# A change to a kernel

A Trainium2 kernel in raw Bass. Each change is traced through the code before it is run; then its result is given, and at the end why.

## The inputs

From the reference program:

~~~python
kernel_name = 'mk_adj_ffn_d1_adj_r2_02df37'
~~~

The reference program's inputs, by name, type and shape:

~~~text
x: float32 [128, 128, 256]
adj: float32 [128, 128, 128]
L0_gnn_Wv: float32 [256, 256]
L0_gnn_bv: float32 [256]
L0_gnn_aw: float32 [512, 1]
L0_gnn_ab: float32 [1]
L0_gnn_Wk: float32 [3, 256, 256]
L0_gnn_bk: float32 [3, 256]
L0_ffn_switch_w: float32 [16, 256]
L0_ffn_switch_b: float32 [16]
L0_ffn_expert_w: float32 [16, 256, 256]
L0_ffn_expert_b: float32 [16, 256]
~~~

## The kernel

This version passes the check below. Parts that the changes do not touch are left out, as marked.

~~~python
from contextlib import ExitStack
import concourse.bass as bass
from concourse import mybir
P = 128
ALU = mybir.AluOpType
ACT = mybir.ActivationFunctionType
F32 = mybir.dt.float32
F32R = mybir.dt.float32r
BF16 = mybir.dt.bfloat16
U32 = mybir.dt.uint32
I32 = mybir.dt.int32
AX_X = mybir.AxisListType.X
EPS = 1e-5
ROW_EPS = 1e-12
SLOPE = 0.2
CAPACITY_FACTOR = 1.2
BODY = 16
G = 4
FILL_AT = 1
NOWHERE = 1.0e6
LAG_X1 = 2
LAG_XFT = 3
LAG_ROUTE = 7
LAG_OUT = 10
LEAD_STATS = 7
LEAD_X0 = 2
LEAD_XT = 1
FIRST_STEP = 4
LAG_TILE = 16
REST = 2
def graph_then_experts(nc, x, adj, WvT, bv, aw, ab, Wk, bk, swT, sb_, ewT, eb, out):
    B, N, D = x.shape
    KT = D // P
    E = swT.shape[1]
    TOK = B * N
    CAP = int(CAPACITY_FACTOR * TOK / E)
    TILES = P * E
    TOP = E * CAP + E - 1
    ROWS = E * (P + CAP)
    TILE_U = E * P
    ROW = D + 4
    NMR, RSTD, PROB, TOKEN = D, D + 1, D + 2, D + 3
    NV = 4
    W0C = D + NV
    PASSES = B // BODY
    RB, RI, RY = 4, 8, 8
    EPP = 2
    NB = BODY // G
    NG = B // G
    WOVEN = B + 1 - FIRST_STEP * G - LAG_TILE
    STEPPED = (NG - FIRST_STEP) * G
    LASTS = 2 * E - 1
    NT = STEPPED + LASTS
    assert N == P and Wk.shape[0] == 3 and B % BODY == 0 and G == 4
    rowbuf = nc.dram_tensor("rowbuf", [ROWS, ROW], F32, kind="Internal").ap()
    parts = nc.dram_tensor("parts", [2, E, D], F32R, kind="Internal").ap()
    with ExitStack() as ctx:
        def sb(name, shape, dt=F32):
            return ctx.enter_context(nc.sbuf_tensor(name, shape, dt))
        def psum(name):
            return ctx.enter_context(nc.psum_tensor(name, [P, 512], F32))
        def sem(name):
            return ctx.enter_context(nc.semaphore(name))
        ps_z0 = [psum("ps_z0a"), psum("ps_z0b")]
        ps_z12 = [psum("ps_z12a"), psum("ps_z12b")]
# ... lines 66 to 109 left out
        ain = sb("ain", [P, BODY, N])
        rows = sb("rows", [P, BODY, ROW])
        rin = sb("rin", [P, RI, ROW])
        od = sb("od", [P, 2 * G, D])
# ... lines 114 to 150 left out
        far = sb("far", [P, G])
        idx = sb("idx", [P, 2 * G], U32)
        pr = sb("pr", [P, G])
        oa = sb("oa", [P, 2, G])
# ... lines 155 to 190 left out
        d_fill = sem("d_fill")
        d_scat = [sem(f"d_scat{q}") for q in range(NB)]
        d_out = [sem(f"d_out{q}") for q in range(2)]
        s_fill = sem("s_fill")
# ... lines 195 to 239 left out
        s_pos = sem("s_pos")
        s_slot = sem("s_slot")
        s_tok = sem("s_tok")
        s_odw = sem("s_odw")
        s_ewh = sem("s_ewh")
# ... lines 245 to 256 left out
        RO1, RO2 = 4, 8
        block = ctx.enter_context(nc.Block())
        def phase_a(eng, slot_fn, first, last):
            def run(it, lo, hi):
                for k in range(lo, hi):
                    slot_fn(it, k)
            run(0, first, BODY)
            for it in range(1, PASSES - 1):
                run(it, 0, BODY)
            run(PASSES - 1, 0, BODY + last)
        def valid(it, rel):
            return not isinstance(it, int) or 0 <= it * BODY + rel < B
        def ge(eng, s, value):
            if not isinstance(value, int) or value > 0:
                eng.wait_ge(s, value)
        def alone(eng):
            eng.sem_inc(s_passed, 1)
        def bat(it, rel):
            return it * NB + rel // G
        def xr(i):
            return 2 + i % 2 if i < WOVEN else i % RB
        def before_in(i):
            return max((j for j in range(max(0, i - RB), i) if xr(j) == xr(i)), default=-1)
        def step_of(i):
            return min(i // G, STEPPED // G) + 1
        def woven(it, k):
            i = it * BODY + k - FIRST_STEP * G - LAG_TILE
            return i if 0 <= i < WOVEN else None
        def tailed(it, k):
            i = it * BODY + k - (B + 1 + REST) + WOVEN
            return i if i >= WOVEN else None
        fill = rin[:, RI - 1, :]
        ewh_f = ewh[:].rearrange("p e t f -> p (e t f)")
        ewl_f = ewl[:].rearrange("p e t f -> p (e t f)")
        ewr_f = ewr[:].rearrange("p e t f -> p (e t f)")
        EW = KT * D
        def piece_at(it, k):
            m = it * BODY + k - 1
            return m if 0 <= m < E * KT else None
        def piece(w, m):
            return w[:, m * D:(m + 1) * D]
        def staged(m):
            return ewr_f[:, m % (EPP * KT) * D:(m % (EPP * KT) + 1) * D]
        @block.sync
        def _(sp):
            xd = x.rearrange("(c g) n d -> c n g d", g=G)
            ad = adj.rearrange("(c g) n m -> c n g m", g=G)
            outd = out.rearrange("(c g) n d -> c n g d", g=G)
            def load(c, q):
                sp.dma_start(xin[:, q * G:(q + 1) * G, :], xd[c]).then_inc(d_x[q], 16)
                sp.dma_start(ain[:, q * G:(q + 1) * G, :], ad[c]).then_inc(d_a[q], 16)
            def load_expert(e):
                if e >= EPP:
                    sp.wait_ge(s_ewl, (e - EPP + 1) * KT)
                sp.dma_start(ewr[:, e % EPP], ewT[e].rearrange("(t p) f -> p t f", p=P)).then_inc(d_ew[e % EPP], 16)
            sp.dma_start(xin[:, 0:G, :], xd[0]).then_inc(d_x[0], 16)
            sp.dma_start(wvt, WvT.rearrange("(t p) d -> p t d", p=P)).then_inc(d_v, 16)
            sp.dma_start(awt[:], aw.rearrange("p (h t) -> p h t", h=2)).then_inc(d_v, 16)
            sp.dma_start(bvt[:], bv).then_inc(d_v, 16)
            sp.dma_start(abt[:], ab.rearrange("(a o) -> a o", a=1).to_broadcast([P, 1])).then_inc(d_v, 16)
            for r in range(2):
                sp.dma_start(bkr[r:r + 1, :, :], bk.rearrange("(a k) d -> a k d", a=1)).then_inc(d_w, 16)
            for kt in range(KT):
                ks = slice(kt * P, (kt + 1) * P)
                sp.dma_start(w12r[:, kt, 0:D], Wk[2, ks, :]).then_inc(d_w, 16)
                sp.dma_start(w12r[:, kt, D:2 * D], Wk[1, ks, :]).then_inc(d_w, 16)
                sp.dma_start(w0r[:, kt, 0:D], Wk[0, ks, :]).then_inc(d_w, 16)
            sp.dma_start(xin[:, G:2 * G, :], xd[1]).then_inc(d_x[1], 16)
            sp.dma_start(ain[:, 0:G, :], ad[0]).then_inc(d_a[0], 16)
            sp.dma_start(swb[:], sb_.rearrange("(a o) -> a o", a=1).to_broadcast([P, E])).then_inc(d_w, 16)
            sp.dma_start(sw[:], swT.rearrange("(t p) e -> p t e", p=P)).then_inc(d_w, 16)
            sp.dma_start(ain[:, G:2 * G, :], ad[1]).then_inc(d_a[1], 16)
            sp.dma_start(ebr[:], eb).then_inc(d_eb, 16)
            sp.wait_ge(s_vc, KT + 4)
            sp.dma_start(bkh[1:2, :].bitcast(F32), bkl[0:1, :].bitcast(F32)).then_inc(d_bkh, 16)
# ... lines 332 to 342 left out
            def store(c):
                sp.wait_ge(s_odw, (c + 1) * G)
                par = c % 2
                sp.dma_start(outd[c], od[:, par * G:(par + 1) * G, :]).then_inc(d_out[par], 16)
            def load_tile(i):
                if i >= RI:
                    sp.wait_ge(b_fin, i - RI + 1)
                first = sp.value_load(tab_row[0:1, i:i + 1], min_val=0, max_val=TOP)
                sp.dma_start(rin[:, i % RI, :], rowbuf[bass.ds(first, P, E), :]).then_inc(d_row[i % RI], 16)
            def load_step(c):
                sp.wait_ge(d_scat[c % NB], 16 * G * (c // NB + 1))
                if c == FIRST_STEP:
                    sp.wait_ge(d_fill, 16)
                if c >= FIRST_STEP:
                    sp.wait_ge(s_tab, c - FIRST_STEP + 1)
                    for i in range((c - FIRST_STEP) * G, (c - FIRST_STEP + 1) * G):
                        load_tile(i)
# ... lines 360 to 381 left out
        def _(pool):
            pool.memset(fill, 0.0).then_inc(s_pc, 1)
            pool.wait_ge(s_pc, 1)
            pool.memset(rin[:, RI - 1, TOKEN:ROW], NOWHERE).then_inc(s_fill, 1)
            pool.memset(onesf[:], 1.0).then_inc(s_pc, 1)
            pool.memset(steps_bf[:], float(E)).then_inc(s_pc, 1)
            pool.memset(mhalf[:], -0.5).then_inc(s_pc, 1)
            pool.memset(cvec[:], 0.0).then_inc(s_pc, 1)
            pool.memset(w0r[:, :, D:W0C], 0.0).then_inc(s_pc, 1)
            pool.memset(two_ones[:].bitcast(F32), 0.0).then_inc(s_pc, 1)
            pool.memset(bkh[:].bitcast(F32), 0.0).then_inc(s_pc, 1)
            pool.wait_ge(s_pc, 8)
            pool.memset(two_ones[0:2, :].bitcast(F32), 1.0).then_inc(s_pc, 1)
            pool.affine_select(ident[:], onesf[:], pattern=[[1, P]], compare_op=ALU.is_equal, fill=0.0,
                               base=0, channel_multiplier=-1).then_inc(s_pc, 1)
            pool.affine_select(before_bf[:], steps_bf[:], pattern=[[1, P]], compare_op=ALU.is_gt, fill=0.0,
                               base=0, channel_multiplier=-1).then_inc(s_pc, 1)
            pool.iota(rev[:], pattern=[[0, G], [-1, E]], base=E, channel_multiplier=0,
                      allow_small_or_imprecise_dtypes=True).then_inc(s_pc, 1)
            pool.iota(pos[:, 1, G * E:(G + 1) * E], pattern=[[1, E]], base=0, channel_multiplier=0,
                      allow_small_or_imprecise_dtypes=True).then_inc(s_pc, 1)
            pool.iota(rows[:, 0:G, TOKEN], pattern=[[P, G]], base=0, channel_multiplier=1,
                      allow_small_or_imprecise_dtypes=True).then_inc(s_tok, 1)
            def slot_fn(it, k):
                g = k + LEAD_X0
                if valid(it, g):
                    q = g // G % 2
                    if g % G == 0:
                        pool.wait_ge(s_ve1, bat(it, g) + 1)
                        pool.tensor_tensor(r1[:, q, :], ve1[:, q, :], mhalf[:], ALU.pow).then_inc(s_r1, 1)
                        pool.wait_ge(s_r1, bat(it, g) + 1)
                    ge(pool, s_x0t, it * BODY + g - 1)
                    alone(pool)
                    pool.tensor_scalar(x0[:, g % 2, :], xin[:, g % BODY, :], nm1[:, q, g % G:g % G + 1],
                                       r1[:, q, g % G:g % G + 1], ALU.add, ALU.mult).then_inc(s_x0, 1)
                i = woven(it, k - 1)
                if i is not None:
                    scatter(i)
                g = k - LAG_X1 - G
                if g % G == 0 and valid(it, g):
                    r = g % BODY
                    pool.wait_ge(s_ve2, bat(it, g) + 1)
                    pool.tensor_tensor(rows[:, r:r + G, RSTD], ve2[:, g // G % 2, :], mhalf[:],
                                       ALU.pow).then_inc(s_r2, 1)
                g = k - LAG_OUT
                if valid(it, g):
                    r = g % BODY
                    b2 = g // G % 2
                    i = b2 * G + g % G
                    if it * BODY + g == 0:
                        pool.wait_ge(d_fill, 16)
                        alone(pool)
                    if g % G == 0:
                        pool.wait_ge(s_slot, bat(it, g) + 1)
                        if not (isinstance(it, int) and it == 0 and g == 0):
                            pool.wait_ge(s_tok, bat(it, g))
                            alone(pool)
                            rp = (r - G) % BODY
                            pool.tensor_scalar(rows[:, r:r + G, TOKEN], rows[:, rp:rp + G, TOKEN],
                                               float(G * P), None, ALU.add).then_inc(s_tok, 1)
                        pool.wait_ge(s_tok, bat(it, g) + 1)
                        alone(pool)
                    pool.indirect_dma_start(
                        out=rowbuf, out_offset=bass.IndirectOffsetOnAxis(ap=idx[:, i:i + 1], axis=0),
                        in_=rows[:, r, :], in_offset=None, bounds_check=last_row, oob_is_err=False,
                    ).then_inc(d_scat[r // G], 16)
                if it * BODY + k > B:
                    i = tailed(it, k)
                    if i is not None and i > WOVEN:
                        scatter(i - 1)
            def scatter(i):
                c = min(i // G + FIRST_STEP, NG - 1)
                if i % G == 0 and i <= STEPPED - G:
                    if i == 0:
                        for b in range(c):
                            pool.wait_ge(d_out[b % 2], 16 * (b // 2 + 1))
                    pool.wait_ge(d_out[c % 2], 16 * (c // 2 + 1))
                pool.wait_ge(b_fin, i + 1)
                pool.indirect_dma_start(
                    out=out.rearrange("g n d -> (g n) d"),
                    out_offset=bass.IndirectOffsetOnAxis(ap=tok[:, i % RY:i % RY + 1], axis=0),
                    in_=yo[:, i % RY, :], in_offset=None, bounds_check=top_row, oob_is_err=False,
                ).then_inc(b_sc[i % RY], 16)
            pool.iota(done[:], pattern=[[1, E]], base=0, channel_multiplier=0,
                      allow_small_or_imprecise_dtypes=True).then_inc(s_tk, 1)
            pool.iota(most[:], pattern=[[1, E]], base=E * CAP, channel_multiplier=0,
                      allow_small_or_imprecise_dtypes=True).then_inc(s_tk, 1)
            pool.iota(nth[:], pattern=[[TILE_U, LASTS]], base=0, channel_multiplier=0,
                      allow_small_or_imprecise_dtypes=True).then_inc(s_tk, 1)
            pool.iota(p16[:], pattern=[[0, 1]], base=0, channel_multiplier=E,
                      allow_small_or_imprecise_dtypes=True).then_inc(s_tk, 1)
            pool.memset(ones_e[:], 1.0).then_inc(s_tk, 1)
            pool.memset(full[:], 0).then_inc(s_tk, 1)
            pool.memset(start[:], 0.0).then_inc(s_tk, 1)
            pool.memset(kept[:], 0.0).then_inc(s_tk, 1)
            pool.memset(step_u[:], 0.0).then_inc(s_tk, 1)
            pool.wait_ge(s_tk, 9)
            pool.iota(step_u[:, :, E - 1], pattern=[[TILE_U, LASTS]], base=TILE_U, channel_multiplier=0,
                      allow_small_or_imprecise_dtypes=True).then_inc(s_tk, 1)
            last_row = pool.to_reg(ROWS - 1)
            top_row = pool.to_reg(TOK - 1)
            pool.memset(ebp[:].bitcast(F32), 0.0).then_inc(s_ebz, 1)
            pool.wait_ge(s_pc, 13)
            phase_a(pool, slot_fn, -LEAD_X0, LAG_OUT)
            for i in range(WOVEN + LAG_OUT - REST - 2, NT):
                scatter(i)
        @block.scalar
        def _(act):
# ... lines 490 to 492 left out
            def slot_fn(it, k):
                g = k + LEAD_XT
                gx = k - LAG_XFT
                if it == 0 and k == FILL_AT:
                    act.dma_start(rowbuf[0:E * P].rearrange("(p o) r -> p o r", o=E),
                                  fill.rearrange("p (o r) -> p o r", o=1).to_broadcast([P, E, ROW])).then_inc(d_fill, 16)
                if valid(it, g):
# ... lines 500 to 509 left out
                if valid(it, go):
                    b2 = go // G % 2
                    j = go % G
                    if j == 0:
                        act.wait_ge(s_slot, bat(it, go) + 1)
                        ge(act, d_out[b2], 16 * 2 * it + 16 * ((go // G - b2) // 2))
                    act.activation(od[:, b2 * G + j, :], rows[:, go % BODY, 0:D], ACT.Identity,
                                   bias=oc[:, b2, j:j + 1], scale=oa[:, b2, j:j + 1]).then_inc(s_odw, 1)
                if valid(it, g):
                    act.wait_ge(s_tz2, it * BODY + g + 1)
                    act.copy(z1[:, g % 2, :], ps_z12[g % 2][:, D:2 * D]).then_inc(s_z1, 1)
                i = woven(it, k)
                if i is not None:
                    high(i)
                g = k
                if valid(it, g):
                    act.wait_ge(s_st, it * BODY + g + 1)
                    ge(act, s_em, it * BODY + g - 1)
                    act.activation(e1[:, g % 2, :], ps_t[:, 0:P], ACT.Exp, bias=svs[:, g % 2, 1:2])
                    act.activation(e2[:, g % 2, :], ps_t[:, 0:P], ACT.Exp, bias=svs[:, g % 2, 2:3],
                                   scale=SLOPE).then_inc(s_e, 1)
                    act.wait_ge(s_z12, it * BODY + g + 1)
                    act.copy(z2[:, g % 2, :], ps_z12[g % 2][:, 0:D]).then_inc(s_z2, 1)
                g = k - LAG_X1 - G + 1
                if g % G == 0 and valid(it, g):
                    q = g // G % 2
                    act.wait_ge(s_mv2, it * BODY + g + G)
                    act.mul(nm2[:, q, :], mv2[:, q * G:(q + 1) * G, 0], -1.0)
                    act.add(ve2[:, q, :], mv2[:, q * G:(q + 1) * G, 1], EPS).then_inc(s_ve2, 1)
                g = k + LEAD_STATS - G
                if g % G == 0 and valid(it, g):
                    q = g // G % 2
                    act.wait_ge(s_mv1, it * BODY + g + G)
                    act.mul(nm1[:, q, :], mv1[:, q * G:(q + 1) * G, 0], -1.0)
                    act.add(ve1[:, q, :], mv1[:, q * G:(q + 1) * G, 1], EPS).then_inc(s_ve1, 1)
                g = k - LAG_ROUTE
                if g % G == 0 and valid(it, g):
                    act.wait_ge(s_df, bat(it, g) + 1)
                    act.activation(ex[:], df[:], ACT.Exp).then_inc(s_ex, 1)
                m = piece_at(it, k + 1)
                if m is not None:
                    act.wait_ge(d_ew[m // KT % EPP], 16 * (m // KT // EPP + 1))
                    act.copy(piece(ewh_f, m), staged(m)).then_inc(s_ewh, 1)
                i = woven(it, k + 1)
                if i is not None:
                    norm(i)
                if it * BODY + k == B + 1:
                    for i in range(3):
                        norm(WOVEN + i)
                if it * BODY + k == B + REST:
                    for i in range(2):
                        high(WOVEN + i)
                i = tailed(it, k)
                if i is not None:
                    tile(i)
            def norm(i):
                act.wait_ge(d_row[i % RI], 16 * (i // RI + 1))
                ge(act, b_xt, before_in(i) + 1)
                if i == WOVEN:
                    act.wait_ge(s_x0t, B)
                act.activation(x0[:, xr(i), :], rin[:, i % RI, 0:D], ACT.Identity, bias=rin[:, i % RI, NMR:NMR + 1],
                               scale=rin[:, i % RI, RSTD:RSTD + 1]).then_inc(b_xf, 1)
            def high(i):
                act.wait_ge(b_xt, i + 1)
                src = ps_tile if i < WOVEN else ps_bx[i % 3]
                act.copy(xth[:, xr(i), :], src[:, 0:D]).then_inc(b_hi, 1)
            def tile(i):
                if i + 2 < NT:
                    high(i + 2)
                if i + 3 < NT:
                    norm(i + 3)
            phase_a(act, slot_fn, -LEAD_STATS, LAG_OUT)
            for i in range(WOVEN + LAG_OUT - REST - 1, NT):
                tile(i)
        @block.vector
        def _(dve):
            vc = [0]
            def link(ins):
                vc[0] += 1
                ins.then_inc(s_vc, 1)
                dve.wait_ge(s_vc, vc[0])
            def set_up():
                dve.wait_ge(d_w, 16 * (3 * KT + 4))
                link(dve.tensor_tensor(bks[:, 0, :], bkr[:, 0, :], bkr[:, 1, :], ALU.add))
                link(dve.tensor_tensor(bks[:, 1, :], bks[:, 0, :], bkr[:, 2, :], ALU.add))
                link(dve.tensor_copy(bkh[0:2, :], bks[:, 1, :]))
                link(dve.tensor_tensor(bkl[:], bks[:, 1, :], bkh[0:2, :].bitcast(F32), ALU.subtract))
# ... lines 597 to 604 left out
                link(dve.tensor_tensor(w0l[:], w0r, w0h[:].bitcast(F32), ALU.subtract))
                link(dve.tensor_tensor(csum[:, 0:1], cjs[:, 0:1], cjs[:, 1:2], ALU.add))
                link(dve.tensor_tensor(cvec[:, 1:2], csum[:, 0:1], abt[:], ALU.add))
                link(dve.tensor_scalar(cvec[:, 2:3], cvec[:, 1:2], SLOPE, None, ALU.mult))
            def expert_biases(it, k):
                if isinstance(it, int) and it == 0 and k == 0:
                    dve.wait_ge(d_eb, 16)
                    dve.tensor_copy(ebh[:], ebr[:]).then_inc(s_eb, 1)
                if isinstance(it, int) and it == 0 and k == 1:
                    dve.wait_ge(s_eb, 1)
                    dve.tensor_tensor(ebl[:], ebr[:], ebh[:].bitcast(F32), ALU.subtract).then_inc(s_eb, 1)
            def slot_fn(it, k):
                def n(rel):
                    return it * BODY + rel + 1
                def step(lag):
                    c, rest = divmod(it * BODY + k - lag, G)
                    return c if rest == 0 and FIRST_STEP <= c < NG - 1 else None
                counts, chooses = step(LAG_ROUTE + 3), step(LAG_ROUTE + 4)
                names, advances = step(LAG_ROUTE + 5), step(LAG_ROUTE + 6)
                gr = k - LAG_ROUTE
                gp = gr - 1
                routes = gr % G == 0 and valid(it, gr)
                places = gp % G == 0 and valid(it, gp)
                gf = gp - 1
                completes = gf % G == 0 and valid(it, gf)
                g = k - LAG_X1
                if valid(it, g):
                    r = g % BODY
                    dve.wait_ge(s_tz1, n(g))
                    if g % G == 0:
                        ge(dve, d_scat[r // G], it * 16 * G + 16 * G * (g // BODY))
                        ge(dve, s_odw, it * BODY + g - BODY + G)
                    dve.scalar_tensor_tensor(rows[:, r, 0:D], ps_z0[g % 2][:, 0:D], 0.0, xin[:, r, :],
                                             ALU.max, ALU.add).then_inc(s_x1, 1)
                i = woven(it, k - 1)
                if i is not None:
                    finish(i)
                if routes:
# ... lines 643 to 648 left out
                if valid(it, g):
# ... lines 650 to 652 left out
                    dve.tensor_tensor(xtl[:, g % 2, :], ps_xt[:, 0:D], xth[:, g % 2, :].bitcast(F32),
                                      ALU.subtract).then_inc(s_x0l, 1)
                if counts is not None:
                    backlog(counts)
                if chooses is not None:
                    picked(chooses)
                if names is not None:
                    tile_experts(names)
                if advances is not None:
                    advanced(advances)
                if it * BODY + k == 2:
# ... lines 664 to 671 left out
                if valid(it, g):
                    dve.wait_ge(s_x1, n(g))
                    dve.bn_stats(st2[:, g % 2, :], rows[:, g % BODY, 0:D]).then_inc(s_st2, 1)
                if routes:
                    top_logit(it, gr)
                if counts is not None:
                    whole_tiles(counts)
                g = k
                if valid(it, g):
                    dve.wait_ge(s_z0, n(g))
                    dve.tensor_tensor(svs[:, g % 2, :], ps_z0[g % 2][:, D:W0C], cvec[:], ALU.add).then_inc(s_sv, 1)
                if counts is not None:
                    running(counts)
                if chooses is not None:
                    tile_rows(chooses)
                if names is not None:
                    reached(names)
                if routes:
                    differences(it, gr)
                if completes:
                    default_factors(it, gf)
                g = k - LAG_X1
                if valid(it, g):
                    dve.wait_ge(s_st2, n(g))
                    alone(dve)
                    dve.bn_aggr(mv2[:, g % (2 * G), :], st2[:, g % 2, :]).then_inc(s_mv2, 1)
                g = k + LEAD_STATS - 1
                if valid(it, g):
                    dve.wait_ge(s_st1, n(g))
                    alone(dve)
                    dve.bn_aggr(mv1[:, g % (2 * G), :], st1[:, g % 2, :]).then_inc(s_mv1, 1)
                if counts is not None:
                    starts(counts)
                    passed(counts)
                if names is not None:
                    limits(names)
                if routes:
                    candidates(it, gr)
                if completes:
                    row_of_token(it, gf)
                g = k + LEAD_STATS
                if valid(it, g):
                    if g % G == 0:
                        dve.wait_ge(d_x[g % BODY // G], 16 * it + 16 * (g // BODY) + 16)
                    dve.bn_stats(st1[:, g % 2, :], xin[:, g % BODY, :]).then_inc(s_st1, 1)
                if counts is not None:
                    rises(counts)
                i = woven(it, k)
                if i is not None:
                    low(i)
                m = piece_at(it, k)
                if m is not None:
                    dve.wait_ge(s_ewh, m + 1)
                    dve.tensor_tensor(piece(ewl_f, m), staged(m), piece(ewh_f, m).bitcast(F32),
                                      ALU.subtract).then_inc(s_ewl, 1)
                if counts is not None:
                    steps(counts)
                if routes:
                    first_candidate(it, gr)
                g = k
                c = g % 2
                if valid(it, g):
                    dve.wait_ge(s_e, n(g))
                    dve.tensor_tensor(em[:, c, :], e1[:, c, :], e2[:, c, :], ALU.max).then_inc(s_em, 1)
                if routes:
                    one_hot(it, gr)
                if places:
                    positions(it, gp)
                if valid(it, g):
                    dve.wait_ge(s_em, n(g))
                    if g % G == 0:
                        dve.wait_ge(d_a[g // G], 16 * it + 16)
                    dve.tensor_tensor_reduce(al[:, c, :], ain[:, g % BODY, :], em[:, c, :], 1.0, ROW_EPS,
                                             ALU.mult, ALU.add, rs[:, c:c + 1]).then_inc(s_al, 1)
                if places:
                    own_positions(it, gp)
                if valid(it, g):
                    dve.wait_ge(s_al, n(g))
                    dve.reciprocal(ri[:, c:c + 1], rs[:, c:c + 1]).then_inc(s_ri, 1)
                if places:
                    own_rows(it, gp)
                if valid(it, g):
                    dve.wait_ge(s_ri, n(g))
                    dve.tensor_scalar(tm[:, c, :], al[:, c, :], ri[:, c:c + 1], None, ALU.mult).then_inc(s_tm, 1)
                expert_biases(it, k)
                s = it * BODY + k
                if s == B + REST:
                    for i in range(2):
                        low(WOVEN + i)
                i = tailed(it, k)
                if i is not None:
                    tile(i)
                if s == B + LAG_ROUTE - 1:
# ... lines 765 to 767 left out
            NRO = 11
            def over_experts(v):
                return v.rearrange("p (g o) -> p g o", o=1).to_broadcast([P, G, E])
            def per_expert(v):
                return v.rearrange("p (g e) -> p g e", e=E)
            def centred():
                dve.wait_ge(s_sws, 1)
                dve.scalar_tensor_tensor(
                    swc[:], ps_log[:, 2 * G * E:2 * G * E + E].rearrange("p (o e) -> p o e", o=1)
                    .to_broadcast([P, KT, E]), -1.0 / D, sw[:], ALU.mult, ALU.add).then_inc(s_swc, 1)
            def scaled_logits(it, g):
                b = bat(it, g)
                r = g % BODY
                dve.wait_ge(s_log, b + 1)
                dve.wait_ge(s_r2, b + 1)
                dve.tensor_tensor(lg[:], per_expert(ps_log[:, g // G % 2 * G * E:(g // G % 2 + 1) * G * E]),
                                  over_experts(rows[:, r:r + G, RSTD]), ALU.mult).then_inc(s_lgr, 1)
            def add_bias(it, g):
                b = bat(it, g)
                dve.wait_ge(s_lgr, b + 1)
                dve.tensor_tensor(lg[:], lg[:], swb[:].rearrange("p (o e) -> p o e", o=1).to_broadcast([P, G, E]),
                                  ALU.add).then_inc(s_lgb, 1)
            def top_logit(it, g):
                dve.wait_ge(s_lgb, bat(it, g) + 1)
                dve.tensor_reduce(mx[:], lg[:], AX_X, ALU.max).then_inc(s_ro, 1)
            def differences(it, g):
                dve.wait_ge(s_ro, bat(it, g) * NRO + 1)
                dve.tensor_tensor(df[:], lg[:], over_experts(mx[:]), ALU.subtract).then_inc(s_df, 1)
            def candidates(it, g):
                dve.wait_ge(s_df, bat(it, g) + 1)
                dve.scalar_tensor_tensor(wr[:], df[:], 0.0, rev[:], ALU.is_equal, ALU.mult).then_inc(s_ro, 1)
            def first_candidate(it, g):
                dve.wait_ge(s_ro, bat(it, g) * NRO + 2)
                dve.tensor_reduce(mr[:], wr[:], AX_X, ALU.max).then_inc(s_ro, 1)
            def one_hot(it, g):
                dve.wait_ge(s_ro, bat(it, g) * NRO + 3)
                dve.tensor_tensor(oh[:, g // G % 2], rev[:], over_experts(mr[:]), ALU.is_equal).then_inc(s_oh, 1)
            def sum_probs(it, g):
                dve.wait_ge(s_ex, bat(it, g) + 1)
                dve.tensor_reduce(sx[:], ex[:], AX_X, ALU.add).then_inc(s_ro, 1)
            def probability(it, g):
                r = g % BODY
                dve.wait_ge(s_ro, bat(it, g) * NRO + 4)
                dve.reciprocal(rows[:, r:r + G, PROB], sx[:]).then_inc(s_ro, 1)
            def positions(it, g):
                b2 = g // G % 2
                dve.wait_ge(s_pre, bat(it, g) + 1)
                if not isinstance(it, int) or g + it * BODY > 0:
                    dve.wait_ge(s_pos, bat(it, g))
                dve.tensor_tensor(
                    per_expert(pos[:, b2, :]), per_expert(ps_t[:, 2 * P:2 * P + (G + 1) * E]),
                    pos[:, 1 - b2, G * E:(G + 1) * E].rearrange("p (o e) -> p o e", o=1)
                    .to_broadcast([P, G + 1, E]), ALU.add).then_inc(s_pos, 1)
            def own_positions(it, g):
                b2 = g // G % 2
                dve.wait_ge(s_pos, bat(it, g) + 1)
                dve.wait_ge(s_oh, bat(it, g) + 1)
                dve.tensor_tensor(sel[:], oh[:, b2], per_expert(pos[:, b2, 0:G * E]), ALU.mult).then_inc(s_ro, 1)
            def own_rows(it, g):
                dve.wait_ge(s_ro, bat(it, g) * NRO + 6)
                dve.tensor_reduce(slot[:], sel[:], AX_X, ALU.add).then_inc(s_ro, 1)
            def fields(it, g):
                r = g % BODY
                return bat(it, g), g // G % 2, r, rows[:, r:r + G, :]
            def norm_field(it, g):
                b, b2, r, f = fields(it, g)
                dve.wait_ge(s_r2, b + 1)
                dve.tensor_tensor(f[:, :, NMR], nm2[:, b2, :], f[:, :, RSTD], ALU.mult).then_inc(s_ro, 1)
            def dropped(it, g):
                b, b2, r, f = fields(it, g)
                dve.wait_ge(s_ro, b * NRO + 7)
                dve.tensor_scalar(far[:], slot[:], float(E * CAP), NOWHERE, ALU.is_ge, ALU.mult).then_inc(s_ro, 1)
                dve.tensor_tensor(pr[:], f[:, :, PROB], f[:, :, RSTD], ALU.mult).then_inc(s_ro, 1)
            def default_factors(it, g):
                b, b2, r, f = fields(it, g)
                ge(dve, s_odw, it * BODY + g - G)
                dve.wait_ge(s_ro, b * NRO + 8)
                dve.tensor_tensor(oc[:, b2, :], f[:, :, PROB], f[:, :, NMR], ALU.mult).then_inc(s_ro, 1)
                dve.wait_ge(s_ro, b * NRO + 10)
                dve.tensor_scalar(oa[:, b2, :], pr[:], 1.0, None, ALU.add)
            def row_of_token(it, g):
                b, b2, r, f = fields(it, g)
                ge(dve, d_scat[(r // G - 2) % NB], it * 16 * G + 16 * G * ((g // G - 2) // NB + 1))
                dve.scalar_tensor_tensor(idx[:, b2 * G:(b2 + 1) * G], far[:], float(E * P), slot[:], ALU.add,
                                         ALU.add).then_inc(s_slot, 1)
            NPK = 12
            def by_tile(v, n):
                return v.rearrange("p (t o) -> p t o", o=1).to_broadcast([P, n, E])
            def by_expert(v, n):
                return v.rearrange("p (o e) -> p o e", o=1).to_broadcast([P, n, E])
            def count_of(c):
                return pos[:, c % 2, G * E:(G + 1) * E]
            def after(c, n):
                dve.wait_ge(s_pick, (c - FIRST_STEP) * NPK + n)
            def backlog(c):
                dve.wait_ge(s_pos, c + 1)
                if c == FIRST_STEP:
                    dve.wait_ge(s_tk, 10)
                else:
                    after(c, 0)
                dve.scalar_tensor_tensor(left[:], count_of(c), float(TOP), done[:], ALU.min,
                                         ALU.subtract).then_inc(s_pick, 1)
            def whole_tiles(c):
                after(c, 1)
                dve.tensor_scalar(full[:, 1:1 + E], left[:], -TILE_U, None, ALU.bitwise_and).then_inc(s_pick, 1)
            def running(c):
                after(c, 2)
                dve.tensor_tensor_scan(upto[:], ones_e[:], full[:], 0.0, ALU.mult, ALU.add).then_inc(s_pick, 1)
            def starts(c):
                after(c, 3)
                dve.tensor_tensor(start[:, 0:E], done[:], upto[:, 0:E], ALU.subtract).then_inc(s_pick, 1)
            def passed(c):
                dve.tensor_tensor(past[:, 0:G, :], by_expert(upto[:, 1:1 + E], G), by_tile(nth[:, 0:G], G),
                                  ALU.is_gt).then_inc(s_pick, 1)
            def rises(c):
                after(c, 4)
                dve.tensor_tensor(rise[:], start[:, 0:E], start[:, 1:1 + E], ALU.subtract).then_inc(s_pick, 1)
            def steps(c):
                after(c, 6)
                dve.tensor_tensor(pick[:, 0:G, :], step_u[:, 0:G, :], by_expert(rise[:], G),
                                  ALU.add).then_inc(s_pick, 1)
            def picked(c):
                after(c, 7)
                dve.tensor_tensor(pick[:, 0:G, :], pick[:, 0:G, :], past[:, 0:G, :], ALU.mult).then_inc(s_pick, 1)
            def tile_rows(c):
                after(c, 8)
                i = (c - FIRST_STEP) * G
                with nc.allow_low_precision(reason="whole numbers, summed in float32 and below 2**24"):
                    dve.tensor_reduce(tab_row[:, i:i + G], pick[:, 0:G, :], AX_X, ALU.add).then_inc(s_pick, 1)
            def tile_experts(c):
                after(c, 9)
                i = (c - FIRST_STEP) * G
                dve.tensor_scalar(tab_exp[:, i:i + G], tab_row[:, i:i + G], E - 1, None,
                                  ALU.bitwise_and).then_inc(s_tab, 1)
            def reached(c):
                dve.scalar_tensor_tensor(want[:], start[:, 0:E], float(G * TILE_U), done[:], ALU.add,
                                         ALU.max).then_inc(s_pick, 1)
            def limits(c):
                dve.tensor_tensor(have[:], full[:, 1:1 + E], done[:], ALU.add).then_inc(s_pick, 1)
            def advanced(c):
                after(c, 11)
                dve.tensor_tensor(done[:], want[:], have[:], ALU.min).then_inc(s_pick, 1)
# ... lines 910 to 923 left out
            def last_tiles():
                def link(n, ins):
                    ins.then_inc(s_pick, 1)
                    after(NG, n)
                after(NG, 0)
                count = count_of(NG - 1)
                link(1, dve.scalar_tensor_tensor(left[:], count, float(TOP), done[:], ALU.min, ALU.subtract))
                link(2, dve.tensor_scalar(left[:], left[:], float(TILE_U - E), None, ALU.add))
                link(3, dve.tensor_scalar(full[:, 1:1 + E], left[:], -TILE_U, None, ALU.bitwise_and))
                link(4, dve.tensor_tensor_scan(upto[:], ones_e[:], full[:], 0.0, ALU.mult, ALU.add))
                link(5, dve.tensor_tensor(start[:, 0:E], done[:], upto[:, 0:E], ALU.subtract))
                link(6, dve.tensor_tensor(rise[:], start[:, 0:E], start[:, 1:1 + E], ALU.subtract))
                link(7, dve.tensor_tensor(past, by_expert(upto[:, 1:1 + E], LASTS), by_tile(nth[:], LASTS),
                                          ALU.is_gt))
                link(8, dve.tensor_tensor(pick, step_u[:], by_expert(rise[:], LASTS), ALU.add))
                link(9, dve.tensor_tensor(pick, pick, past, ALU.mult))
                link(10, dve.tensor_reduce(base[:], pick, AX_X, ALU.add))
# ... lines 941 to 949 left out
            def low(i):
                dve.wait_ge(b_hi, i + 1)
                src = ps_tile if i < WOVEN else ps_bx[i % 3]
                dve.tensor_tensor(xtl[:, xr(i), :], src[:, 0:D], xth[:, xr(i), :].bitcast(F32),
                                  ALU.subtract).then_inc(b_lo, 1)
            def finish(i):
                c, r = i % RY, i % RI
                src = ps_tile[:, D:2 * D] if i < WOVEN else ps_by[i % 2][:, 0:D]
                dve.wait_ge(b_y, i + 1)
                ge(dve, b_sc[c], 16 * (i // RY))
                if i < STEPPED:
                    dve.tensor_copy(tok[:, c:c + 1], rin[:, r, TOKEN:ROW])
                else:
                    dve.tensor_tensor(tok[:, c:c + 1], rin[:, r, TOKEN:ROW], mask[:, i - STEPPED:i - STEPPED + 1],
                                      ALU.max)
                dve.scalar_tensor_tensor(yo[:, c, :], src, rin[:, r, PROB:PROB + 1],
                                         rin[:, r, 0:D], ALU.mult, ALU.add).then_inc(b_fin, 1)
            def tile(i):
                if i + 2 < NT:
                    low(i + 2)
                finish(i)
# ... lines 971 to 981 left out
        def _(pe):
# ... lines 983 to 991 left out
            mm.then_inc(s_pe0, 1)
            def product(psum_out, part, lhs_h, lhs_l, rhs_h, rhs_l, start=False, stop=False):
                return pe.matmul(psum_out, lhs_l if part == 2 else lhs_h, rhs_l if part == 1 else rhs_h,
                                 start=start, stop=stop, skip_group_check=True)
            PARTS = [(part, t) for part in range(3) for t in range(KT)]
            def slot_fn(it, k):
                def n(rel):
                    return it * BODY + rel + 1
                c = k % 2
                def times_w(psum_out, w_h, w_l, steps, stop):
                    for part, t in steps:
                        ts = slice(t * P, (t + 1) * P)
                        mm = product(psum_out, part, xth[:, c, ts], xtl[:, c, ts], w_h[:, t, :], w_l[:, t, :],
                                     start=(part == 0 and t == 0), stop=stop and (part, t) == PARTS[-1])
                    return mm
# ... lines 1007 to 1032 left out
                if valid(it, g):
                    pe.wait_ge(s_tm, n(g))
                    gr = k - LAG_ROUTE - 2
                    if gr % G == 0 and valid(it, gr):
                        pe.wait_ge(s_pos, bat(it, gr) + 1)
                    pe.transpose(ps_t[:, P:2 * P], tm[:, d, :], ident[:]).then_inc(s_tt, 1)
                if valid(it, k):
# ... lines 1040 to 1051 left out
                if gr % G == 0 and valid(it, gr):
                    pe.wait_ge(s_oh, bat(it, gr) + 1)
                    if not valid(it, g):
                        pe.wait_ge(s_pos, bat(it, gr))
                    ohf = oh[:, gr // G % 2].rearrange("p g e -> p (g e)")
                    o = 2 * P
# ... lines 1058 to 1135 left out
            def tile(i):
                if i + 2 < NT:
                    turn(i + 2)
                expert(i)
# ... lines 1140 to 1142 left out
def kernel(x, adj, L0_gnn_Wv, L0_gnn_bv, L0_gnn_aw, L0_gnn_ab, L0_gnn_Wk, L0_gnn_bk, L0_ffn_switch_w,
# ... lines 1144 to 1156 left out
    for name, a in ins.items():
        a = np.ascontiguousarray(a)
        arrays[f"in_{name}"] = a
        args.append(nc.dram_tensor(f"in_{name}", a.shape, mybir.dt.from_np(a.dtype), kind="ExternalInput").ap())
    out = nc.dram_tensor("out_0", list(x.shape), mybir.dt.float32, kind="ExternalOutput").ap()
# ... lines 1162 to 1165 left out
~~~

## The check

Each version is built for the chip and then run in the instruction-level simulator with its race detector on. The run must end, and the outputs must be finite and agree with the reference within bounds. A version can fail by a data race, a semaphore race, a deadlock, NaN or inf, wrong values, a read of memory that it has not written, or a refusal by the build. The simulator fills memory that was never written with NaN and refuses most reads of bytes that still belong to an earlier tile. The race detector takes semaphore waits and drains, with what follows from them, as order. Queue order serves between TensorE's matmuls and transposes, except in the row-tile case below; on another engine it does not order a compute instruction's write after an earlier compute instruction's read, whatever the distance. It also counts as data races, when nothing orders them, two engines on one PSUM bank and 32-partition quadrant, reads included; two matmuls from different row tiles of one tiling mode into one bank and quadrant; and two Pool instructions in which different Q7 cores both read or both write the same 16 partitions, the cores being counted from each operand's start partition. A wait on an engine's compute instruction covers its earlier compute instructions. Most reads of SBUF or PSUM bytes last written under another tensor's name are refused, padding included.

## Change 1, to the kernel above

~~~diff
--- before.py
+++ after.py
@@ -26,7 +26,7 @@
 LEAD_X0 = 2
 LEAD_XT = 1
 FIRST_STEP = 4
-LAG_TILE = 16
+LAG_TILE = 14
 REST = 2
 def graph_then_experts(nc, x, adj, WvT, bv, aw, ab, Wk, bk, swT, sb_, ewT, eb, out):
     B, N, D = x.shape
@@ -424,31 +424,34 @@
                     pool.tensor_tensor(rows[:, r:r + G, RSTD], ve2[:, g // G % 2, :], mhalf[:],
                                        ALU.pow).then_inc(s_r2, 1)
                 g = k - LAG_OUT
-                if valid(it, g):
+                if valid(it, g) and g % G == 0:
                     r = g % BODY
-                    b2 = g // G % 2
-                    i = b2 * G + g % G
                     if it * BODY + g == 0:
                         pool.wait_ge(d_fill, 16)
                         alone(pool)
-                    if g % G == 0:
-                        pool.wait_ge(s_slot, bat(it, g) + 1)
-                        if not (isinstance(it, int) and it == 0 and g == 0):
-                            pool.wait_ge(s_tok, bat(it, g))
-                            alone(pool)
-                            rp = (r - G) % BODY
-                            pool.tensor_scalar(rows[:, r:r + G, TOKEN], rows[:, rp:rp + G, TOKEN],
-                                               float(G * P), None, ALU.add).then_inc(s_tok, 1)
-                        pool.wait_ge(s_tok, bat(it, g) + 1)
+                    pool.wait_ge(s_slot, bat(it, g) + 1)
+                    if it * BODY + g > 0:
+                        pool.wait_ge(s_tok, bat(it, g))
                         alone(pool)
-                    pool.indirect_dma_start(
-                        out=rowbuf, out_offset=bass.IndirectOffsetOnAxis(ap=idx[:, i:i + 1], axis=0),
-                        in_=rows[:, r, :], in_offset=None, bounds_check=last_row, oob_is_err=False,
-                    ).then_inc(d_scat[r // G], 16)
+                        rp = (r - G) % BODY
+                        pool.tensor_scalar(rows[:, r:r + G, TOKEN], rows[:, rp:rp + G, TOKEN],
+                                           float(G * P), None, ALU.add).then_inc(s_tok, 1)
+                    pool.wait_ge(s_tok, bat(it, g) + 1)
+                    alone(pool)
+                if valid(it, g) and g % G < 2:
+                    for h in range(2):
+                        row_scatter(g - g % G + 2 * (g % G) + h)
                 if it * BODY + k > B:
                     i = tailed(it, k)
                     if i is not None and i > WOVEN:
                         scatter(i - 1)
+            def row_scatter(g):
+                r = g % BODY
+                i = g // G % 2 * G + g % G
+                pool.indirect_dma_start(
+                    out=rowbuf, out_offset=bass.IndirectOffsetOnAxis(ap=idx[:, i:i + 1], axis=0),
+                    in_=rows[:, r, :], in_offset=None, bounds_check=last_row, oob_is_err=False,
+                ).then_inc(d_scat[r // G], 16)
             def scatter(i):
                 c = min(i // G + FIRST_STEP, NG - 1)
                 if i % G == 0 and i <= STEPPED - G:
~~~

### Trace

1. Diff hunks in order.
- `LAG_TILE` goes from 16 to 14. It feeds `WOVEN`, `woven`, `tailed`, `xr` and `before_in`, and so the slots of x0/xth/xtl, the choice between ps_tile and ps_bx/ps_by, and the placement of `norm`, `high`, `low`, `finish` and `scatter`.
- The Pool's LAG_OUT block: the token field and its waits run once per batch (`g % G == 0`), touching rows, s_slot, s_tok, d_fill and s_passed.
- The row scatters are issued two per slot in the first two slots of a batch, touching idx, rows, rowbuf and d_scat.
- New helper `row_scatter(g)`, same DMA and same `d_scat[r // G]`.

2. Does the regrouped scatter cover every row once? For batch 4, g=16 comes at slot s=it*BODY+k=26: `g - g % G + 2 * (g % G) + h` gives 16, 17. At s=27, g=17 gives 18, 19. g=18 and 19 do nothing. That is four increments of 16 on `d_scat[0]`, as `16 * G * (c // NB + 1)` expects. For the last batch, g=B-4 at s=B+6 gives B-4 and B-3, then B-2 and B-1 at s=B+7. In the helper, idx column `g // G % 2 * G + g % G` is the old one. Counts close.

3. Are all rows of the batch ready for the earlier issue? x1 of g is written at s=g+2, so g=19 at s=21. PROB, RSTD and NMR are written per batch, and `row_of_token` ends batch 4 at s=16+9=25 with `.then_inc(s_slot, 1)`. Pool waits `s_slot, bat+1` at s=26, and that covers DVE's earlier instructions. TOKEN for all four rows is written before `pool.wait_ge(s_tok, bat(it, g) + 1)`. rows 18 and 19 are therefore complete at s=27. The overwrite of idx two batches on waits `d_scat`, and the reuse of rows waits `d_scat[r // G]`. No race is found.

4. Condition `it * BODY + g > 0` against the old `not (it == 0 and g == 0)`: both skip only batch 0. Batch 0's TOKEN comes from the iota with s_tok=1, and `wait_ge(s_tok, 1)` holds. `d_fill` is still waited before the first scatter. Closed.

5. New numbers for tiles. `WOVEN` = B+1-16-14 = B-29 (was B-31). Woven i = s-30 (was s-32); tailed i = s-(B+3)+B-29 = s-32. Pool: `scatter(WOVEN-1)` at s=B+1, `scatter(WOVEN)` at s=B+4, `scatter(WOVEN+5)` at s=B+9, and the trailing loop starts at WOVEN+6. Act: `tile(WOVEN+6)` at s=B+9, trailing loop from WOVEN+7. No tile is skipped or doubled.

6. Slot map at the hand-over. B is a multiple of 16, so WOVEN mod 4 moves from 1 to 3. WOVEN uses slot 3, then 0, 1, 2. `before_in(WOVEN)`=WOVEN-2 (odd, slot 3), and WOVEN+3 gets WOVEN-1 (slot 2). WOVEN+1 and WOVEN+2 take slots 0 and 1, covered by `act.wait_ge(s_x0t, B)` at i==WOVEN, which is issued first. For x0 this holds. For xth, `high` waits `b_xt`; the PE's order of turn and expert is left out, so that part stays unresolved.

7. Is the table in time for the earlier `norm`? `norm(0)` is now at the end of Act's s=29. Step 4: counts at s=26+... `step(LAG_ROUTE + 3)` gives c=4 at s=16+10=26, chooses 27, names 28, so `s_tab`=1 in DVE's s=28. The row scatters finish issue at s=27. A middle step: c has s_tab at 4c+12, and its first norm is at 4c+13. For c=NG-2, B+4 and B+5. For c=NG-1, norm(B-20) is at B+9, while the block at `s == B + LAG_ROUTE - 1` is at B+6 (its content is left out). The producers precede by a slot. No cycle here.

8. Output guard: `scatter((c-4)*G)` comes at s=4c+15 and waits `d_out` of store(c), which needs `s_odw` (c+1)*4. With go taken as LAG_OUT behind, Act issues those by 4c+13. The definition of go and the SP's ordering of stores are left out, so this is not decided further.

9. Expert weights: which slot produces the last piece? `piece_at` gives m = s-1, bounded by `E * KT`. Act copies piece m to ewh at s=m (`piece_at(it, k + 1)`); DVE writes ewl piece m at s=m+1, after `low` in the slot. The last ewl piece is written in DVE slot E*KT.

10. Size of E*KT. ps_z12 holds `D:2 * D` in a 512-column bank, so D ≤ 256. ps_z0 holds D+4 columns in separate banks; with D=128 all 388 columns would fit one bank, so the split points to D=256, KT=2. For E: after STEPPED=B-16 tiles, 16 tiles' worth of tokens plus up to E-1 partial tiles remain, 15+E in all; `LASTS = 2 * E - 1` equals that at E=16. FIRST_STEP=4 fits too: 20 batches of 128 tokens less 15 partials leave at least 4 whole tiles. So E*KT=32, inferred rather than printed.

11. Who consumes the weights first? Tile 0's expert product may use any of 16 experts, since the table is run-time data. It lies between `low(0)`, DVE slot 30, and `finish(0)`, which is in DVE slot 31 near the top: `i = woven(it, k - 1)`, then `dve.wait_ge(b_y, i + 1)`. By then DVE has issued ewl pieces 0..29 (slots 1..30). Pieces 30 and 31, both of expert 15, come later in DVE slot 31 and in slot 32.

12. The same count in the passing code: `finish(0)` stands early in slot 33, `low(0)` in slot 32, and piece 31 in slot 32. All 32 pieces are issued just before the first `b_y` wait. A lag of 16 fits exactly, which also supports step 10; two slots less leaves two pieces short.

13. What follows? The PE's wait is in left-out lines of expert or slot_fn. The reader of ewl must be ordered after all of `s_ewl`, and since the expert is known only at run time the natural wait is `s_ewl` ≥ E*KT = 32 before tile 0. With that wait, PE holds tile 0 until s_ewl=32; DVE stands at `wait_ge(b_y, 1)` in slot 31 with s_ewl=30; pieces 30 and 31 are behind it on the same queue. The Trainium skill lists VectorE's queue as strict FIFO only through the TensorE page's queue depths, and a blocked wait lets nothing later pass. That is a cycle of PE and DVE. Were no full wait present, the fault could be a race or stale read instead.

14. Could the weight staging escape by another path? `load_expert(15)` waits `s_ewl` ≥ 28, reached at DVE slot 28, and Act's `s_ewh` pieces 30 and 31 are at slots 30 and 31. Neither issues the DVE subtraction. Only DVE slots 31 and 32 do, so the cycle has no exit.

15. Weighing. The regrouped row scatters close at s_slot, s_tok and d_scat. The lag is the fault: the first tile is finished in slot 31, before pieces 30 and 31 exist. On every schedule with the full weight wait this stops the run. The remaining doubt is the inferred E*KT and the unseen PE wait. The forecast is a deadlock between PE waiting on `s_ewl` and DVE waiting on `b_y`.

Verdict before the run: it deadlocks (chance of passing: 14 in 100).

### Result

The version deadlocked.

~~~text
DeadlockException: Deadlock detected!
simulate(): machine quiescent with 13 timeline(s) still parked — deadlock:
  Core 0: PE waits for DVE, DVE waits for PE.
  Core 0: PE is stuck at I-13922 (EventSemaphore, just before kernel.py:1128): s_ewl (Sem175) is 30 and must be >= 32. DVE I-7892 (TensorTensor, kernel.py:728) would add 1, but comes 20 instructions after I-7858, where DVE is stuck; 1 more instruction would add to it.
  Core 0: DVE is stuck at I-7858 (TensorCopy, kernel.py:964): b_y (Sem191) is 0 and must be >= 1. PE I-13961 (Matmult, kernel.py:1137) would add 1, but comes 15 instructions after I-13922, where PE is stuck; 142 more instructions would add to it.
  Core 0: PL is stuck at I-2710 (DMACopy,
~~~

## Trying a fix

Steps 11 to 13 found this: `LAG_TILE = 14` puts `finish(0)`'s `b_y` wait ahead of two subtractions, so `s_ewl` is 30 of 32. A repair must issue both pieces before that wait and keep the lag; the message is cut at PL.

~~~diff
--- before.py
+++ after.py
@@ -294,4 +294,9 @@
             m = it * BODY + k - 1
             return m if 0 <= m < E * KT else None
+        def pieces_at(it, k):
+            m = piece_at(it, k)
+            if m is None or m == E * KT - 1:
+                return range(0)
+            return range(m, E * KT if m == E * KT - 2 else m + 1)
         def piece(w, m):
             return w[:, m * D:(m + 1) * D]
@@ -532,4 +537,7 @@
                     act.activation(e2[:, g % 2, :], ps_t[:, 0:P], ACT.Exp, bias=svs[:, g % 2, 2:3],
                                    scale=SLOPE).then_inc(s_e, 1)
+                    for m in pieces_at(it, k + 1):
+                        act.wait_ge(d_ew[m // KT % EPP], 16 * (m // KT // EPP + 1))
+                        act.copy(piece(ewh_f, m), staged(m)).then_inc(s_ewh, 1)
                     act.wait_ge(s_z12, it * BODY + g + 1)
                     act.copy(z2[:, g % 2, :], ps_z12[g % 2][:, 0:D]).then_inc(s_z2, 1)
@@ -550,8 +558,4 @@
                     act.wait_ge(s_df, bat(it, g) + 1)
                     act.activation(ex[:], df[:], ACT.Exp).then_inc(s_ex, 1)
-                m = piece_at(it, k + 1)
-                if m is not None:
-                    act.wait_ge(d_ew[m // KT % EPP], 16 * (m // KT // EPP + 1))
-                    act.copy(piece(ewh_f, m), staged(m)).then_inc(s_ewh, 1)
                 i = woven(it, k + 1)
                 if i is not None:
@@ -640,4 +644,8 @@
                     dve.scalar_tensor_tensor(rows[:, r, 0:D], ps_z0[g % 2][:, 0:D], 0.0, xin[:, r, :],
                                              ALU.max, ALU.add).then_inc(s_x1, 1)
+                for m in pieces_at(it, k):
+                    dve.wait_ge(s_ewh, m + 1)
+                    dve.tensor_tensor(piece(ewl_f, m), staged(m), piece(ewh_f, m).bitcast(F32),
+                                      ALU.subtract).then_inc(s_ewl, 1)
                 i = woven(it, k - 1)
                 if i is not None:
@@ -723,9 +731,4 @@
                 if i is not None:
                     low(i)
-                m = piece_at(it, k)
-                if m is not None:
-                    dve.wait_ge(s_ewh, m + 1)
-                    dve.tensor_tensor(piece(ewl_f, m), staged(m), piece(ewh_f, m).bitcast(F32),
-                                      ALU.subtract).then_inc(s_ewl, 1)
                 if counts is not None:
                     steps(counts)
~~~

Act copies pieces 30 and 31 in slot 30, right after the `e2` activation whose result DVE uses in its own slot 30; both come from one expert load. DVE subtracts both in slot 31 before `finish(0)`, so `s_ewl` reaches 32. Each piece still counts once. The remaining risks are the unprinted placement of SP's expert loads and a second fault of the shorter lag, such as an xth slot or a table order, hidden until now. Chance of passing: 72 in 100.

The patched version passed the check.

The run confirms that lag 14 and the regrouped scatters pass once pieces 30 and 31 precede `finish(0)`. It cures the cycle, though the patched version was not run on a chip. Moving every Act piece before `s_z12` guarded against left-out PE order and was not tested alone; every z2 copy in those slots now stands behind a `d_ew` wait. Moving DVE's pieces ahead of `finish` recovers one slot and the pairing one more, so a still shorter lag needs more.

## Why change 1 failed

The rule is in-order issue: an increment queued behind a blocked wait cannot release it, and the Trainium skill's TensorE page gives VectorE's queue as strict FIFO. Before the change, lag 16 put `finish(0)` in slot 33, after the last piece in slot 32. A chip would hang on every schedule too: the cycle lies in the program's own semaphores and queue order, not in a checker rule (not run on a chip).

The trace in hindsight. The forecast before the run was right, and steps 11 to 13 decided it. Step 10 inferred E*KT = 32 and step 13 guessed the PE wait from left-out lines; the result confirms both and rules out step 13's alternative of a race or stale read.

Step 8, "comes at s=4c+15", holds only for woven tiles: for c = NG-3, `scatter(B-28)` runs through `tailed` at B+5, which is 4c+17. Step 7, "precede by a slot", is wrong for its last case: B+6 to B+9 is three slots. Step 13's "only through the TensorE page's queue depths" is wrong in "only": the Trainium skill's PSUM page also calls VectorE's queue strict FIFO.

The doubts in steps 6 and 8 rested on left-out lines; the patched version keeps lag 14 and the regrouped scatters, and the check finds no fault there.

To carry over. When a change moves a wait on a consumer earlier, as a shorter lag does, count the increments that the consumer itself waits for. Those queued behind that wait on the same in-order queue cannot come, so the others must reach the full amount.
